# A change to a kernel

A Trainium2 kernel in raw Bass. Each change is traced through the code before it is run; then its result is given, and at the end why.

## The inputs

From the reference program:

~~~python
kernel_name = 'mk_adaln_ffn_d1_seqx_r8_1971d6'
~~~

The reference program's inputs, by name, type and shape:

~~~text
x: float32 [32, 128, 128]
fside_BxS_0: float32 [32, 128]
itok_BxSxS_0_4: int32 [32, 128, 128]
fside_BxSxS_0: float32 [32, 128, 128]
cond_2048: float32 [32, 256]
mask_BxS_ff1: float32 [32, 128]
mask_BxS_ff0: float32 [32, 128]
L0_cond_init_mem: float32 [1, 128]
L0_cond_w_qin: float32 [128, 128]
L0_cond_b_qin: float32 [128]
L0_cond_w_pl: float32 [128, 128]
L0_cond_b_pl: float32 [128]
L0_cond_w_pc: float32 [128, 128]
L0_cond_b_pc: float32 [128]
L0_cond_w_q: float32 [128, 384]
L0_cond_b_q: float32 [128]
L0_cond_w_k: float32 [128, 384]
L0_cond_b_k: float32 [128]
L0_cond_w_v: float32 [128, 384]
L0_cond_b_v: float32 [128]
L0_cond_w_pk: float32 [128, 128]
L0_cond_b_pk: float32 [128]
L0_cond_w_pv: float32 [128, 128]
L0_cond_b_pv: float32 [128]
L0_cond_w_mu: float32 [128, 256]
L0_cond_b_mu: float32 [128]
L0_cond_w_cb: float32 [128, 256]
L0_cond_b_cb: float32 [128]
L0_ffn_in_proj_w: float32 [384, 128]
L0_ffn_in_proj_b: float32 [384]
L0_ffn_out_proj_w: float32 [128, 128]
L0_ffn_out_proj_b: float32 [128]
L0_ffn_ln1_g: float32 [128]
L0_ffn_ln1_b: float32 [128]
L0_ffn_ln2_g: float32 [128]
L0_ffn_ln2_b: float32 [128]
L0_ffn_w_group: float32 [128, 4]
L0_ffn_b_group: float32 [4]
L0_ffn_w_expert: float32 [4, 128, 2]
L0_ffn_b_expert: float32 [4, 2]
L0_ffn_w1: float32 [8, 128, 256]
L0_ffn_b1: float32 [8, 256]
L0_ffn_w2: float32 [8, 256, 128]
L0_ffn_b2: float32 [8, 128]
~~~

## The kernel

This version passes the check below. Parts that the changes do not touch are left out, as marked.

~~~python
from contextlib import ExitStack
import numpy as np
import concourse.bass as bass
from concourse import mybir
F32 = mybir.dt.float32
BF16 = mybir.dt.bfloat16
I32 = mybir.dt.int32
ALU = mybir.AluOpType
ACT = mybir.ActivationFunctionType
AX_X = mybir.AxisListType.X
B, N, D = 32, 128, 128
TOK = B * N
GB = 4
G = B // GB
GT = GB * N
T_ITER = 4
TYPES = 4
ALPHA = 0.2
BIG = float(2.0 ** 53)
NPART = 3
QK = 2 * TYPES
GROUPS_E, EXPERTS, FF = 4, 8, 256
LOGITS = GROUPS_E + EXPERTS
WCOLS = {}
def _columns():
    at = 0
# ... lines 27 to 40 left out
HEADS = 16
HD = D // HEADS
VW = HD + 1
STRIP = 32
# ... lines 45 to 50 stand in the diff
SLOTS = TILES
COUNTED = 6
FIRST = -((EXPERTS * (N - 1) - COUNTED * GT) // N)
# ... lines 54 to 58 left out
EPS = 1e-5
# ... lines 60 to 67 stand in the diff
    return at
NC = _constants()
WORK = 17024
def shape_constants():
    c = np.zeros((128, NC), np.float32)
# ... lines 73 to 89 stand in the diff
    at["iota"][:] = np.arange(EXPERTS) - EXPERTS
    at["base"][:] = np.arange(EXPERTS) * REGION
    at["half"][:] = -0.5
    at["before"][:] = np.triu(np.ones((128, 128)), 1)
# ... lines 94 to 99 left out
def build(nc, x, xT, adj, mask, weights, rowvecs, consts, ids, w1, w2, b2, out):
    sorted_rows = nc.dram_tensor("sorted_rows", (DUMMY + N, ROW), F32, kind="Internal").ap()
    with ExitStack() as ctx:
        def sb(name, shape, dt=F32):
            return ctx.enter_context(nc.sbuf_tensor(name, shape, dt))
        def sem(name):
            return ctx.enter_context(nc.semaphore(name))
        x_t = sb("x_t", [128, TOK])
        ctx_t = sb("ctx_t", [128, TOK])
# ... lines 109 to 111 left out
        ident_h = sb("ident_h", [128, 128], BF16)
# ... lines 113 to 143 left out
        w_v = A(128, 2, GB, 2, D + QK)
        ck_w2 = A(128, T_ITER * B, TYPES)
        bk_w2 = A(128, T_ITER * B * TYPES)
# ... lines 147 to 149 left out
        w_x = A(128, B, D + TYPES + T_ITER * TYPES)
# ... lines 151 to 153 left out
        logit = A(128, GB, N)
        leaky = A(128, GB, N)
        expo = A(128, GB, N)
        prob = A(128, GB, N)
# ... lines 158 to 165 stand in the diff
        elu_e = sb("elu_e", [128, B])
        elu_s = sb("elu_s", [128, B])
        cmd = sb("cmd", [128, T_ITER, B])
        ck = sb("ck", [128, T_ITER * B])
        cv = sb("cv", [128, T_ITER, B])
        bq_w1 = sb("bq_w1", [128, TYPES])
        query_fold = sb("query_fold", [128, 3, TYPES])
# ... lines 173 to 180 stand in the diff
        inv = sb("inv", [128, GB])
        xc_s = Bf(128, 4, GT)
        v_a = Bf(128, 2, GB, VROW)
        nmp = Bf(128, 2, PER_R, N, dt=BF16)
# ... lines 185 to 239 left out
        turn = sb("turn", [128, EXPERTS])
# ... lines 241 to 270 left out
        def W(name, c=0, n=D):
            a = WCOLS[name][0] + c * D
            return w[:, a:a + n]
        def bias(name):
            a = WCOLS["bias"][0] + BIAS[name]
            return w[:, a:a + 1]
        def C(name):
            a, b = CCOLS[name]
            return cst[:, a:b]
# ... lines 280 to 283 left out
            return ctx.enter_context(nc.psum_tensor(name, shape, dt))
# ... lines 285 to 296 stand in the diff
        ON = SC[:, 3, 0:N]
        Y0, Y1 = ST[:, 0, :], ST[:, 1, :]
        HB = ST[:, 2, 0:D + LOGITS]
        XT = [SC[:, 2, 0:D], SC[:, 1, 0:D]]
        HT = [ST[:, 0, 0:FF], SC[:, 0, 0:FF]]
        YB = [ST[:, 3, 0:D], SC[:, 3, 0:D]]
# ... lines 303 to 307 left out
        (z_chain, cmd_mm, cmd_ready, ck_mm, cv_mm, ck_ready,
         cv_ready, ckw2_ready, bkw2_ready, bqw1_ready, fold_mm, fold_ready, qfold_mm, kbias_mm,
         kbias_ready, qbias_mm, qbias_ready, consts_ready, wx_ready, wv_const) = (sem(n) for n in (
             "z_chain", "cmd_mm", "cmd_ready",
             "ck_mm", "cv_mm", "ck_ready", "cv_ready", "ckw2_ready", "bkw2_ready", "bqw1_ready", "fold_mm",
             "fold_ready", "qfold_mm", "kbias_mm", "kbias_ready", "qbias_mm", "qbias_ready",
             "consts_ready", "wx_ready", "wv_const"))
# ... lines 315 to 324 stand in the diff
        def S(name):
            if name not in sems:
                sems[name] = sem(name)
            return sems[name]
        STEPS = T_ITER * G
# ... lines 330 to 340 left out
        LAST = 6
# ... lines 342 to 351 stand in the diff
            eng.wait_ge(vx_mm, pair + 1)
            bs = slice(2 * pair, 2 * pair + 2)
            vb = V[:, 2 * (pair % 2):2 * (pair % 2) + 2, :]
            copy(vx[:, bs, :], vb[:, :, 0:D])
            copy(qkx[:, bs, :, 0:TYPES], vb[:, :, D:D + TYPES].unsqueeze(2).broadcast_to([128, 2, T_ITER, TYPES]))
            copy(qkx[:, bs, :, TYPES:QK], vb[:, :, D + TYPES:D + TYPES * (1 + T_ITER)]
                 .rearrange("p b (t i) -> p b t i", i=TYPES)).then_inc(read, 1)
        block = ctx.enter_context(nc.Block())
        @block.sync
        def _(sp):
# ... lines 362 to 365 left out
            sp.dma_start(x_t[:, :], xT).then_inc(in_x, 16)
# ... lines 367 to 413 left out
            for r in range(4):
# ... lines 415 to 420 stand in the diff
            pool.tensor_copy(w_x[:, :, D:D + TYPES],
                             query_fold[:, 0, :].unsqueeze(1).broadcast_to([128, B, TYPES])).then_inc(wx_ready, 1)
            for t in range(T_ITER):
# ... lines 424 to 429 left out
            def key_columns(t, g):
                pool.tensor_copy(w_v[:, g % 2, :, :, D + TYPES:D + QK],
                                 key_fold[:, 1:3, bass.ds(t, 1), g * GB:(g + 1) * GB, :]
                                 .rearrange("p c t b i -> p (t b) c i")).then_inc(wv_ready, 1)
# ... lines 434 to 436 left out
            for g in range(G):
                pool.wait_ge(vx_act, g + 1)
                pool.wait_ge(vx_dve, g + 1)
# ... lines 440 to 459 stand in the diff
            pool.memset(nmp[:, :, :, :], 0.0).then_inc(S("va_zero"), 1)
            pool.wait_ge(S("va_zero"), 1)
            for par in range(2):
                ones = v_a[:, par, :, 0:HEADS * VW].rearrange("p b (h c) -> p b h c", c=VW)[:, :, :, HD]
                pool.memset(ones, 1.0).then_inc(S("va_ones"), 1)
# ... lines 465 to 468 left out
                pool.tensor_tensor(rstd[:, :], ve[:, :], C("half"), ALU.pow).then_inc(S("rstd_ready"), 1)
            def rows_x1(p):
                pool.wait_ge(S("xn_ready"), p + 1)
                bc = lambda n: R(n).unsqueeze(1).broadcast_to([128, GB, D])
                row = rows[:, p % 2, :, :]
# ... lines 474 to 572 left out
        def _(pe):
            flat = "p a n -> p (a n)"
            pe.wait_ge(in_w, 16)
            pe.matmul(U[:, 0:B], W("qin"), w[:, WCOLS["fside"][0]:WCOLS["fside"][1]], start=True, stop=True)\
# ... lines 577 to 592 stand in the diff
                mm = pe.matmul(U[:, TYPES * c:TYPES * (c + 1)], W("wq", c),
                               w[:, WCOLS["w1t"][0]:WCOLS["w1t"][1]], start=True, stop=True)
            mm.then_inc(qfold_mm, 1)
# ... lines 596 to 604 stand in the diff
                if g >= 2:
                    pe.wait_ge(pl_done, g - 1)
                pe.matmul(TB[g % 2][:, :, :].rearrange(flat), W("pl"), x_t[:, g * GT:(g + 1) * GT],
                          start=True, stop=True).then_inc(pl_mm, 1)
            pe.wait_ge(wx_ready, 1 + T_ITER)
            pe.wait_ge(wv_const, 4)
            for b in range(B):
                if b % 2 == 0 and b >= GB:
                    pe.wait_ge(vx_act if b % GB == 0 else vx_dve, b // GB)
                mm = pe.matmul(V[:, b % GB, 0:D + TYPES * (1 + T_ITER)], x_t[:, b * N:(b + 1) * N], w_x[:, b, :],
# ... lines 615 to 737 stand in the diff
                    .then_inc(S("cond_mm"), 1)
            def query(g, out):
                pe.wait_ge(S("cond_ready"), g + 1)
                pe.matmul(out, W("wi", 0), xc_s[:, g % 4, :], start=True, stop=True).then_inc(S("query_mm"), 1)
            def key(g, out):
                pe.wait_ge(S("cond_ready"), g + 1)
                pe.matmul(out, W("wi", 1), xc_s[:, g % 4, :], start=True, stop=True).then_inc(S("key_mm"), 1)
            def value(g, out):
                for b in range(GB):
                    mm = pe.matmul(out[:, b * N:(b + 1) * N], xc_s[:, g % 4, b * N:(b + 1) * N], W("wi", 2),
                                   start=True, stop=True)
                mm.then_inc(S("value_mm"), 1)
            def scores(v):
                g, b = divmod(v, GB)
                if b == 0:
# ... lines 753 to 760 stand in the diff
                                   k_m[at, g % 2, :, b * N:(b + 1) * N], start=True, stop=True)
                    if r % 2:
                        mm.then_inc(S("s_mm"), 1)
            def turned_scores(v):
# ... lines 765 to 773 left out
                for r in range(ROWS_R):
                    at = slice(STRIP * r, STRIP * (r + 1))
                    mm = pe.matmul(ST[:, r, :], ones_h[at, :], rhs_m[at, v % 2, :], start=False, stop=True)
                    if r % 2:
                        mm.then_inc(S("st_mm"), 1)
            def turn_tops(v):
                pe.wait_ge(S("parts_chain"), 4 * (v + 1))
                for i in range(PER_R):
                    mm = pe.transpose(MT[:, i * N:(i + 1) * N], nmp[:, v % 2, i, :], ident_h[:, :])
# ... lines 783 to 942 left out
            for k in range(SLOTS + LAST - 1):
# ... lines 944 to 961 left out
                if 0 <= t < SLOTS:
# ... lines 963 to 971 left out
                    for f in range(2):
                        mm = pe.matmul(HT[t % 2][:, f * N:(f + 1) * N], w1_r[:, t % 4, f * 128:(f + 1) * 128],
                                       xt_s[:, t % 2, :], start=True, stop=True)
                    mm.then_inc(S("ht_mm"), 1)
                if k < SLOTS:
# ... lines 977 to 984 left out
# ... lines 985 to 991 stand in the diff
# ... lines 992 to 996 left out
            dve.tensor_scalar(q_base[:, :], elu_s[:, :], -1.0, None, ALU.add).then_inc(z_chain, 1)
# ... lines 998 to 1005 left out
            dve.tensor_copy(ident_h[:, :], C("ident")).then_inc(consts_ready, 1)
# ... lines 1007 to 1020 left out
            for i in range(TYPES):
                dve.tensor_scalar(penalty[:, :, i, :], adjs, float(i + 1), -BIG, ALU.not_equal, ALU.mult)\
                    .then_inc(pen_done, 1)
# ... lines 1024 to 1032 stand in the diff
            for pair in range(1, B // 2, 2):
                vx_out(dve.tensor_copy, dve, vx_dve, pair)
            def pl_times_pc(s, g):
                dve.wait_ge(pc_done, s + 1)
                dve.scalar_tensor_tensor(plpc[:, g % 2, :], PC[:, :], bias("pc"), pl_t[:, g * GT:(g + 1) * GT],
                                         ALU.add, ALU.mult).then_inc(plpc_done, 1)
# ... lines 1039 to 1050 left out
            def score_columns(s, t, g):
                dve.wait_ge(v_done, s + 1)
                dve.tensor_tensor(qk[:, :, :], V[:, :, D:D + QK],
# ... lines 1054 to 1146 stand in the diff
                dst = v_a[:, g % 2, :, 0:HEADS * VW].rearrange("p b (h c) -> p b h c", c=VW)
                for b in range(GB):
                    op = dve.tensor_tensor(dst[:, b, :, 0:HD],
                                           src[:, b * N:(b + 1) * N].rearrange("p (h c) -> p h c", c=HD),
                                           R("iv").rearrange("p (h c) -> p h c", c=HD), ALU.add)
                op.then_inc(S("value_ready"), 1)
# ... lines 1153 to 1199 left out
                dve.scalar_tensor_tensor(C("gdir"), Y1[:, 0:LOGITS], -1.0 / D, gsum[:, 0, :], ALU.mult, ALU.add)\
# ... lines 1201 to 1204 left out
                dve.tensor_scalar(gsum[:, 0, :], C("gdir"), bias("bo"), None, ALU.mult).then_inc(S("gate_consts"), 1)
# ... lines 1206 to 1234 left out
            def route(p, links):
                bc = lambda ap, n: ap.unsqueeze(2).broadcast_to([128, GB, n])
                per_batch = lambda ap, n: ap.unsqueeze(1).broadcast_to([128, GB, n])
                for n in links:
# ... lines 1239 to 1248 left out
                        op = dve.scalar_tensor_tensor(pick[:, :, :], dg[:, :, :], 0.0, per_batch(C("pref"), 4),
                                                      ALU.is_equal, ALU.mult)
# ... lines 1251 to 1268 left out
                        op = dve.tensor_tensor(oh_h[:, :, :], per_batch(C("iota"), EXPERTS), bc(ev[:, :], EXPERTS),
                                               ALU.is_equal)
# ... lines 1271 to 1290 left out
                    elif n == 21:
                        op = dve.tensor_reduce(slot[:, :], rk2[:, :, :], AX_X, ALU.add)
                    else:
                        op = dve.tensor_copy(slot_i[:, p % 2, :], slot[:, :])
# ... lines 1295 to 1301 stand in the diff
            dve.memset(cs_h[:, :], 0.0).then_inc(S("cs_zero"), 1)
# ... lines 1303 to 1345 left out
                then(dve.tensor_tensor(pad_at[:, :], cnt[:, :], C("base"), ALU.add))
# ... lines 1347 to 1457 left out
        def _(act):
            act.wait_ge(z_chain, 3)
            act.activation(elu_e[:, :], elu_n[:, :], ACT.Exp).then_inc(z_chain, 1)
# ... lines 1461 to 1473 stand in the diff
                    .then_inc(fold_ready if c < 2 else msg_evac, 1)
            act.wait_ge(qfold_mm, 1)
            act.activation(query_fold[:, :, :].rearrange("p c i -> p (c i)"), U[:, 0:3 * TYPES], ACT.Copy)\
                .then_inc(S("u_out"), 1)
            for g in range(G):
                act.wait_ge(pl_mm, g + 1)
                act.activation(pl_t[:, g * GT:(g + 1) * GT], TB[g % 2][:, :, :].rearrange("p a n -> p (a n)"),
                               ACT.Identity, bias=bias("pl")).then_inc(pl_done, 1)
            for pair in range(0, B // 2, 2):
                vx_out(act.copy, act, vx_act, pair)
            def probabilities_out(s):
                act.wait_ge(pt_done, s + 1)
                act.activation(prob_t[:, :, :], PT[:, :, :], ACT.Copy).then_inc(pt_evac, 1)
            def message_out(s, t, g):
                act.wait_ge(msg_done, s + 1)
                for b in range(GB):
                    scale = cv[:, bass.ds(t, 1), g * GB + b:g * GB + b + 1].rearrange("p t b -> p (t b)")
                    op = act.activation(msg_s[:, b * N:(b + 1) * N], M[:, b, :], ACT.Copy, scale=scale)
                op.then_inc(msg_evac, 1)
# ... lines 1493 to 1503 stand in the diff
                    act.wait_ge(pt_done, s)
# ... lines 1505 to 1518 stand in the diff
                    act.activation(ctx_t[:, g * GT:(g + 1) * GT], U[:, :], ACT.Identity, bias=bias("mu"))\
                        .then_inc(S("u_out"), 1)
                else:
                    act.wait_ge(ctx_done, G + s)
# ... lines 1523 to 1550 stand in the diff
            def query_out(g, src):
                act.wait_ge(S("query_mm"), g + 1)
                act.activation(q_s[:, g % 2, :], src, ACT.Identity, scale=float(HD) ** -0.5, bias=iq_s[:, :])\
                    .then_inc(S("query_ready"), 1)
            def key_out(g, src):
                act.wait_ge(S("key_mm"), g + 1)
                act.activation(k_s[:, g % 2, :], src, ACT.Identity, bias=bias("ik")).then_inc(S("key_ready"), 1)
            def mask_queries(g):
                act.wait_ge(S("query_ready"), g + 1)
# ... lines 1560 to 1691 left out
    qt, bqt, wes = a["fside_BxSxS_0"], a["mask_BxS_ff0"], a["cond_2048"]
# ... lines 1693 to 1724 left out
~~~

## The check

Each version is built for the chip and then run in the instruction-level simulator with its race detector on. The run must end, and the outputs must be finite and agree with the reference within bounds. A version can fail by a data race, a semaphore race, a deadlock, NaN or inf, wrong values, a read of memory that it has not written, or a refusal by the build. The simulator fills memory that was never written with NaN and refuses most reads of bytes that still belong to an earlier tile.

## Change 1, to the kernel above

~~~diff
--- before.py
+++ after.py
@@ -45,6 +45,7 @@
 ROWS_R = D // STRIP
 PER_R = HEADS // ROWS_R
 VROW = 192
+VPITCH = 176
 REGION = TOK + N
 ROW = 260
 TILES = TOK // N + EXPERTS - 1
@@ -60,8 +61,7 @@
 CCOLS = {}
 def _constants():
     at = 0
-    for name, n in (("ident", 128), ("gdir", LOGITS), ("ones", 128), ("kmask", 4), ("qind", 4), ("isq", 4), ("isk", 4),
-                    ("hmask", PER_R), ("pref", 4), ("iota", 8), ("base", 8), ("half", 4), ("before", 128),
+    for name, n in (("ident", 128), ("gdir", LOGITS), ("ones", 128), ("hmask", PER_R), ("pref", 4), ("iota", 8), ("base", 8), ("half", 4), ("before", 128),
                     ("start", 32), ("upto", 64), ("tile", 40), ("less", NPART - 1)):
         CCOLS[name] = (at, at + n)
         at += n
@@ -73,17 +73,6 @@
     at = {n: c[:, a:b] for n, (a, b) in CCOLS.items()}
     at["ident"][:] = np.eye(128)
     at["ones"][:] = 1.0
-    for row in range(128):
-        b, r = divmod(row, 32)
-        part, j = divmod(r, QK)
-        if part >= NPART:
-            continue
-        if j < TYPES:
-            at["qind"][row, j] = 1.0
-            at["isq"][row, b] = 1.0
-        else:
-            at["kmask"][row, j - TYPES] = 1.0
-            at["isk"][row, b] = 1.0
     for p in range(128):
         at["hmask"][p, p // HD % PER_R] = 1.0
     at["pref"][:] = np.arange(GROUPS_E, 0, -1)
@@ -158,8 +147,8 @@
         prob_t = A(128, GB, N)
         msg_s = A(128, GT)
         ctx_raw = A(128, GT)
-        t_rhs = sb("t_rhs", [128, TYPES, N], BF16)
-        t_lhs = sb("t_lhs", [128, GB, N], BF16)
+        spread = sb("spread", [128, 1 + TYPES, GB, STRIP], BF16)
+        turned = sb("turned", [128, 1 + TYPES, N], BF16)
         q_base = sb("q_base", [128, B])
         elu_z = sb("elu_z", [128, B])
         elu_n = sb("elu_n", [128, B])
@@ -173,8 +162,7 @@
         qbias = sb("qbias", [128, TYPES])
         qk = sb("qk", [128, GB, QK])
         res1 = sb("res1", [128, GB, QK])
-        parts = sb("parts", [128, GB, 32], BF16)
-        sel_s = sb("sel_s", [128, N], BF16)
+        parts = sb("parts", [128, GB, NPART, QK], BF16)
         neg_top = sb("neg_top", [128, GB])
         shift = sb("shift", [128, GB])
         total = sb("total", [128, GB])
@@ -285,12 +273,14 @@
         SC = bank("SC", [128, ROWS_R, GT])
         ST = bank("ST", [128, ROWS_R, GT])
         four = lambda ap: ap.rearrange("p (a n) -> p a n", a=4)
-        T0, T1 = four(SC[:, 0, :]), four(SC[:, 1, :])
-        V = SC[:, 2:4, :].rearrange("p r (a c) -> p (r a) c", c=256)
-        PC, PT, M, U = ST[:, 0, :], four(ST[:, 1, :]), four(ST[:, 2, :]), ST[:, 3, :]
-        TB = [T0, T1]
-        SEL = PT[:, 0, 0:N // 2].bitcast(BF16)
-        X0, X1 = SC[:, 2, :], SC[:, 3, :]
+        TB = [four(SC[:, b, :]) for b in range(GB)]
+        wide_v = ST[:, 0:2, :].rearrange("p r c -> p (r c)")
+        V = wide_v[:, 0:GB * VPITCH].rearrange("p (a c) -> p a c", c=VPITCH)
+        SEL = wide_v[:, GB * VPITCH:2 * GT].bitcast(BF16)
+        PT = M = four(ST[:, 2, :])
+        PC = U = ST[:, 3, :]
+        M0, PT0, PC0 = four(SC[:, 2, :]), four(SC[:, 3, :]), ST[:, 2, :]
+        X0, X1 = ST[:, 0, :], ST[:, 1, :]
         OT = SC[:, 0, :]
         OQ = SC[:, 1, :]
         MT = SC[:, 2, 0:GT // 2].bitcast(BF16)
@@ -315,10 +305,10 @@
         pl_mm, pl_done, vx_mm, vx_act, vx_dve, pen_done = (sem(n) for n in (
             "pl_mm", "pl_done", "vx_mm", "vx_act", "vx_dve", "pen_done"))
         (pc_done, plpc_done, wv_ready, v_done, qk_done, hi_done, res1_done, mid_done, parts_done,
-         v_evac, sel_done, sel_copied, ops_done, t_done, red_done, top_done, shift_done, leaky_done, exp_done,
+         v_evac, sel_done, sel_copied, placed, t_done, red_done, top_done, shift_done, leaky_done, exp_done,
          inv_done, prob_done, pt_done, pt_evac, msg_done, msg_evac, mu_done, ctx_done) = (sem(n) for n in (
              "pc_done", "plpc_done", "wv_ready", "v_done", "qk_done", "hi_done", "res1_done", "mid_done",
-             "parts_done", "v_evac", "sel_done", "sel_copied", "ops_done", "t_done", "red_done",
+             "parts_done", "v_evac", "sel_done", "sel_copied", "placed", "t_done", "red_done",
              "top_done", "shift_done", "leaky_done", "exp_done", "inv_done", "prob_done", "pt_done",
              "pt_evac", "msg_done", "msg_evac", "mu_done", "ctx_done"))
         sems = {}
@@ -342,10 +332,11 @@
         def rounds(eng, step):
             with eng.Fori(0, T_ITER - 1) as t:
                 for g in range(G):
-                    step(t, g, True, True)
+                    step(t, g)
             for g in range(G):
-                s = (T_ITER - 1) * G + g
-                step(T_ITER - 1, g, s + 1 < STEPS, s + 2 < STEPS)
+                step(T_ITER - 1, g)
+        def ahead(t, g, k):
+            return not isinstance(t, int) or t * G + g + k < STEPS
         def after(t, g, k):
             return t + (g + k) // G, (g + k) % G
         def vx_out(copy, eng, read, pair):
@@ -415,6 +406,12 @@
                 sp.wait_ge(S(f"sent{r}"), 16 * len(range(r, SLOTS, 4)))
         @block.gpsimd
         def _(pool):
+            pool.memset(spread[:, :, :, :], 0.0).then_inc(S("spread_ready"), 1)
+            pool.wait_ge(S("spread_ready"), 1)
+            rows_of = lambda ap: ap[:, :, :, 0:NPART * QK].rearrange("p k b (n j) -> p k b n j", j=QK)
+            pool.memset(rows_of(spread)[:, 0, :, :, TYPES], 1.0).then_inc(S("spread_ready"), 1)
+            for i in range(TYPES):
+                pool.memset(rows_of(spread)[:, 1 + i, :, :, i], 1.0).then_inc(S("spread_ready"), 1)
             pool.wait_ge(S("u_out"), 1)
             pool.wait_ge(fold_ready, 2)
             pool.wait_ge(msg_evac, 1)
@@ -440,20 +437,33 @@
                 bs = slice(g * GB, (g + 1) * GB)
                 pool.tensor_tensor(vx[:, bs, :], vx[:, bs, :], R("bv").unsqueeze(1).broadcast_to([128, GB, D]), ALU.add)\
                     .then_inc(S("vx_ready"), 1)
-            pool.wait_ge(v_done, 1)
-            key_columns(0, 2)
+            def place(s):
+                if not (isinstance(s, int) and s == 0):
+                    pool.wait_ge(sel_done, s)
+                pool.wait_ge(parts_done, s + 1)
+                queries = parts[:, :, :, 0:TYPES]
+                pool.tensor_tensor(rows_of(spread)[:, 0, :, :, 0:TYPES], queries, queries, ALU.max).then_inc(placed, 1)
+                pool.tensor_copy(rows_of(spread)[:, 1:1 + TYPES, :, :, TYPES],
+                                 parts[:, :, :, TYPES:QK].rearrange("p b n i -> p i b n")).then_inc(placed, 1)
+            pool.wait_ge(S("spread_ready"), 2 + TYPES)
+            place(0)
+            for k in range(2, 5):
+                pool.wait_ge(v_done, k - 1)
+                key_columns(0, k)
+                place(k - 1)
             def masked_context(s, t, g):
                 pool.wait_ge(S("u_out"), s + 2)
                 cols = slice(g * GT, (g + 1) * GT)
                 pool.tensor_tensor(ctx_t[:, cols], ctx_raw[:, :], mask_b[:, cols], ALU.mult).then_inc(ctx_done, 1)
-            def step(t, g, front, ahead):
+            def step(t, g):
                 s = t * G + g
-                last_round = isinstance(t, int) and t == T_ITER - 1
-                if not (last_round and s + 3 >= STEPS):
-                    pool.wait_ge(v_done, s + 2)
-                    key_columns(*after(t, g, 3))
-                if not last_round:
+                if ahead(t, g, 5):
+                    pool.wait_ge(v_done, s + 4)
+                    key_columns(*after(t, g, 5))
+                if not isinstance(t, int):
                     masked_context(s, t, g)
+                if ahead(t, g, 4):
+                    place(s + 4)
             rounds(pool, step)
             pool.wait_ge(ctx_done, STEPS)
             pool.memset(v_a[:, :, :, :], 0.0).then_inc(S("va_zero"), 1)
@@ -577,16 +587,16 @@
                 .then_inc(z_chain, 1)
             pe.wait_ge(z_chain, 6)
             for t in range(T_ITER):
-                mm = pe.matmul(M[:, t, 0:B], W("qt", t), q_base[:, :], start=True, stop=True)
+                mm = pe.matmul(M0[:, t, 0:B], W("qt", t), q_base[:, :], start=True, stop=True)
             mm.then_inc(cmd_mm, 1)
             pe.wait_ge(cmd_ready, T_ITER)
             cmds = cmd[:, :, :].rearrange("p t b -> p (t b)")
-            pe.matmul(PT[:, 0, :], W("pk"), cmds, start=True, stop=True).then_inc(ck_mm, 1)
+            pe.matmul(PT0[:, 0, :], W("pk"), cmds, start=True, stop=True).then_inc(ck_mm, 1)
             pe.matmul(U[:, 0:N], W("pv"), cmds, start=True, stop=True).then_inc(cv_mm, 1)
             pe.wait_ge(in_w2, 16)
             pe.wait_ge(ckw2_ready, 1)
             folds = ck_w2[:, :, :].rearrange("p a i -> p (a i)")
-            for c, bk in enumerate((T0, T1, M)):
+            for c, bk in enumerate((TB[0], TB[1], M0)):
                 pe.matmul(bk[:, :, :].rearrange(flat), W("wk", c), folds, start=True, stop=True).then_inc(fold_mm, 1)
             pe.wait_ge(cv_ready, 1)
             for c in range(3):
@@ -596,9 +606,9 @@
             pe.wait_ge(in_c, 16)
             pe.wait_ge(ck_ready, 1)
             pe.wait_ge(bkw2_ready, 1)
-            pe.matmul(PT[:, :, :].rearrange(flat), C("ones"), bk_w2[:, :], start=True, stop=True).then_inc(kbias_mm, 1)
+            pe.matmul(PT0[:, :, :].rearrange(flat), C("ones"), bk_w2[:, :], start=True, stop=True).then_inc(kbias_mm, 1)
             pe.wait_ge(bqw1_ready, 1)
-            pe.matmul(PC[:, 0:TYPES], C("ones"), bq_w1[:, :], start=True, stop=True).then_inc(qbias_mm, 1)
+            pe.matmul(PC0[:, 0:TYPES], C("ones"), bq_w1[:, :], start=True, stop=True).then_inc(qbias_mm, 1)
             pe.wait_ge(in_x, 16)
             pe.wait_ge(fold_ready, 2)
             for g in range(G):
@@ -615,123 +625,130 @@
                                start=True, stop=True)
                 if b % 2:
                     mm.then_inc(vx_mm, 1)
-            def pc(s, g):
+            def pc(s, g, evac):
                 pe.wait_ge(ctx_done, s + 1)
-                pe.wait_ge(plpc_done, s)
+                if not (isinstance(s, int) and s == 0):
+                    pe.wait_ge(plpc_done, s)
+                pe.wait_ge(S("u_out"), evac)
                 pe.matmul(PC[:, :], W("pc"), ctx_t[:, g * GT:(g + 1) * GT], start=True, stop=True).then_inc(pc_done, 1)
-            def v_context(s, g, b):
+            def v_product(s, g):
                 pe.wait_ge(wv_ready, s + 1)
-                pe.wait_ge(qk_done, s)
-                pe.wait_ge(v_evac, s)
-                pe.matmul(V[:, b, 0:D + QK], ctx_t[:, g * GT + b * N:g * GT + (b + 1) * N],
-                          w_v[:, g % 2, b, 0, :], start=b % 2 == 0, stop=False)
-            def v_product(s, g):
+                if not (isinstance(s, int) and s == 0):
+                    pe.wait_ge(qk_done, s)
+                    pe.wait_ge(v_evac, s)
+                for b in range(GB):
+                    pe.matmul(V[:, b, 0:D + QK], ctx_t[:, g * GT + b * N:g * GT + (b + 1) * N],
+                              w_v[:, g % 2, b, 0, :], start=b in (0, 3), stop=False)
                 pe.wait_ge(plpc_done, s + 1)
                 for b in range(GB):
                     mm = pe.matmul(V[:, b, 0:D + QK], plpc[:, g % 2, b * N:(b + 1) * N],
-                                   w_v[:, g % 2, b, 1, :], start=False, stop=b % 2 == 1)
+                                   w_v[:, g % 2, b, 1, :], start=False, stop=b in (2, 3))
                 mm.then_inc(v_done, 1)
-            def sel(s):
-                pe.wait_ge(parts_done, s + 1)
-                if not (isinstance(s, int) and s < 2):
-                    pe.wait_ge(pt_evac, s - 1)
-                pe.transpose(SEL, parts[:, :, :].rearrange("p b r -> p (b r)"), ident_h[:, :]).then_inc(sel_done, 1)
-            def penalties(s, g, bs):
-                for b in bs:
-                    pe.wait_ge(red_done, s * GB + max(b - 1, 0))
-                    pe.matmul(TB[b % 2][:, :, :].rearrange(flat), ident_h[:, :],
+            def turn_parts(s):
+                pe.wait_ge(placed, 2 * s + 2)
+                if not (isinstance(s, int) and s == 0):
+                    pe.wait_ge(sel_copied, s)
+                for k in range(1 + TYPES):
+                    mm = pe.transpose(SEL[:, k * N:(k + 1) * N], spread[:, k, :, :].rearrange("p b r -> p (b r)"),
+                                      ident_h[:, :])
+                mm.then_inc(sel_done, 1)
+            def penalties(s, g):
+                if not (isinstance(s, int) and s == 0):
+                    pe.wait_ge(red_done, s)
+                for b in range(GB):
+                    pe.matmul(TB[b].rearrange(flat), ident_h[:, :],
                               penalty[:, g * GB + b, :, :].rearrange("p i m -> p (i m)"), start=True, stop=False)
-            def score_products(s, bs):
-                for b in bs:
-                    pe.matmul(TB[b % 2][:, :, :].rearrange(flat), t_lhs[:, b, :],
-                              t_rhs[:, :, :].rearrange("p i m -> p (i m)"), start=False, stop=True).then_inc(t_done, 1)
-            def first_scores(s, g):
-                pe.wait_ge(ops_done, s + 1)
-                score_products(s, (0, 1))
-            def last_scores(s, g):
-                pe.wait_ge(S("lhs_done"), s + 1)
-                for b in (2, 3):
-                    penalties(s, g, (b,))
-                    score_products(s, (b,))
+            def score_products(s):
+                pe.wait_ge(sel_copied, s + 1)
+                for b in range(GB):
+                    at = slice(STRIP * b, STRIP * (b + 1))
+                    mm = pe.matmul(TB[b].rearrange(flat), turned[at, 0, :],
+                                   turned[at, 1:1 + TYPES, :].rearrange("p i m -> p (i m)"), start=False, stop=True)
+                mm.then_inc(t_done, 1)
             def turn(s):
                 pe.wait_ge(prob_done, s + 1)
-                pe.wait_ge(sel_copied, STEPS if isinstance(s, int) and s + 1 == STEPS else s + 2)
+                pe.wait_ge(msg_evac, s + 1)
                 for b in range(GB):
                     mm = pe.transpose(PT[:, b, :], prob[:, b, :], C("ident"))
                 mm.then_inc(pt_done, 1)
             def message(s, g):
                 pe.wait_ge(pt_evac, s + 1)
                 pe.wait_ge(v_evac, s + 1)
-                pe.wait_ge(msg_evac, s + 1)
                 for b in range(GB):
                     mm = pe.matmul(M[:, b, :], v_s[:, g % 4, b, :], prob_t[:, b, :], start=True, stop=True)
                 mm.then_inc(msg_done, 1)
             def update_context(s, g):
                 pe.wait_ge(S("u_out"), s + 1)
+                pe.wait_ge(plpc_done, s + 5 if not isinstance(s, int) else min(s + 5, STEPS))
                 pe.matmul(U[:, :], W("mu", 0), ctx_t[:, g * GT:(g + 1) * GT], start=True, stop=False)
             def update_message(s, g):
                 pe.wait_ge(msg_evac, s + 2)
                 pe.matmul(U[:, :], W("mu", 1), msg_s[:, :], start=False, stop=True).then_inc(mu_done, 1)
             pe.wait_ge(qbias_ready, 1)
             pe.wait_ge(kbias_ready, 1)
-            pc(0, 0)
+            pc(0, 0, 1)
             pe.wait_ge(S("wv_query"), 2)
             pe.wait_ge(vx_act, B // GB)
             pe.wait_ge(vx_dve, B // GB)
-            for b in range(GB):
-                v_context(0, 0, b)
             v_product(0, 0)
-            pc(1, 1)
-            pe.wait_ge(consts_ready, 2)
-            sel(0)
-            for b in range(GB):
-                v_context(1, 1, b)
+            pc(1, 1, 1)
             v_product(1, 1)
+            pe.wait_ge(consts_ready, 1)
+            turn_parts(0)
+            pc(2, 2, 1)
             pe.wait_ge(pl_done, G)
             pe.wait_ge(pen_done, TYPES)
-            penalties(0, 0, (0, 1))
-            first_scores(0, 0)
-            last_scores(0, 0)
-            pe.wait_ge(sel_copied, 1)
-            sel(1)
-            penalties(1, 1, (0, 1))
-            pc(2, 2)
-            def step(t, g, front, ahead):
-                s, n, m = t * G + g, (g + 1) % G, (g + 2) % G
+            pe.wait_ge(msg_evac, 1)
+            penalties(0, 0)
+            score_products(0)
+            v_product(2, 2)
+            turn_parts(1)
+            pc(3, 3, 1)
+            penalties(1, 1)
+            score_products(1)
+            v_product(3, 3)
+            turn_parts(2)
+            pc(4, 4, 1)
+            turn(0)
+            message(0, 0)
+            penalties(2, 2)
+            turn_parts(3)
+            def step(t, g):
+                s = t * G + g
                 last_round = isinstance(t, int)
-                if front:
-                    first_scores(s + 1, n)
-                turn(s)
-                if front:
-                    last_scores(s + 1, n)
-                if last_round and g == G - 2:
-                    query(0, PC)
+                if ahead(t, g, 2):
+                    score_products(s + 2)
+                update_context(s, g)
+                update_message(s, g)
+                if ahead(t, g, 1):
+                    turn(s + 1)
+                if ahead(t, g, 4):
+                    v_product(s + 4, (g + 4) % G)
+                if ahead(t, g, 5):
+                    pc(s + 5, (g + 5) % G, s + 2)
+                if last_round and g == G - 4:
                     pe.wait_ge(v_evac, STEPS)
                     pe.wait_ge(qk_done, STEPS)
+                    pe.wait_ge(S("u_out"), STEPS - G + 2)
+                    cond(0, X0)
+                if last_round and g == G - 3:
+                    pe.wait_ge(sel_copied, STEPS)
+                    query(0, X1)
                     key(0, X0)
-                    value(0, X1)
+                if last_round and g == G - 2:
+                    pe.wait_ge(S("key_ready"), 1)
+                    value(0, X0)
+                    pe.wait_ge(S("query_ready"), 1)
+                    pe.wait_ge(S("u_out"), STEPS - G + 3)
+                    cond(1, X1)
                 if last_round and g == G - 1:
                     scores(0)
-                if ahead:
-                    for b in range(GB):
-                        v_context(s + 2, m, b)
-                    v_product(s + 2, m)
-                message(s, g)
-                if not (last_round and s + 3 >= STEPS):
-                    pc(s + 3, (g + 3) % G)
-                if ahead:
-                    sel(s + 2)
-                if ahead:
-                    penalties(s + 2, m, (0, 1))
-                update_context(s, g)
-                if last_round and g == G - 3:
-                    pe.wait_ge(plpc_done, STEPS)
-                    pe.wait_ge(S("u_out"), STEPS - G + 2)
-                    cond(0, PC)
-                if last_round and g == G - 1:
-                    pe.wait_ge(S("u_out"), STEPS - G + 3)
-                    cond(1, PC)
-                update_message(s, g)
+                if ahead(t, g, 1):
+                    message(s + 1, (g + 1) % G)
+                if ahead(t, g, 3):
+                    penalties(s + 3, (g + 3) % G)
+                if ahead(t, g, 4):
+                    turn_parts(s + 4)
             def cond(g, out):
                 pe.matmul(out, W("cb", 0), x_t[:, g * GT:(g + 1) * GT], start=True, stop=False)
                 pe.matmul(out, W("cb", 1), ctx_t[:, g * GT:(g + 1) * GT], start=False, stop=True)\
@@ -753,8 +770,7 @@
                     pe.wait_ge(S("query_ready"), g + 1)
                     pe.wait_ge(S("km_ready"), PER_R * (g + 1))
                 if v == 0:
-                    pe.wait_ge(red_done, STEPS * GB)
-                    pe.wait_ge(S("value_ready"), 1)
+                    pe.wait_ge(red_done, STEPS)
                 for r in range(ROWS_R):
                     at = slice(STRIP * r, STRIP * (r + 1))
                     mm = pe.matmul(SC[:, r, :], q_s[at, g % 2, b * N:(b + 1) * N],
@@ -985,7 +1001,6 @@
                     pe.transpose(XT[k % 2], tile_s[:, k % RING, 0:D], C("ident")).then_inc(S("xt_mm"), 1)
         @block.vector
         def _(dve):
-            dve.memset(parts[:, :, :], 0.0).then_inc(consts_ready, 1)
             dve.wait_ge(in_w, 16)
             dve.wait_ge(z_chain, 1)
             dve.tensor_scalar(elu_z[:, :], U[:, 0:B], bias("qin"), None, ALU.add).then_inc(z_chain, 1)
@@ -1024,9 +1039,9 @@
                 if i == 1:
                     dve.wait_ge(kbias_mm, 1)
                     dve.tensor_copy(kbias[:, :, :, :].rearrange("p t b i -> p (t b i)"),
-                                    PT[:, :, :].rearrange("p a n -> p (a n)")).then_inc(kbias_ready, 1)
+                                    PT0[:, :, :].rearrange("p a n -> p (a n)")).then_inc(kbias_ready, 1)
                     dve.wait_ge(qbias_mm, 1)
-                    dve.tensor_copy(qbias[:, :], PC[:, 0:TYPES]).then_inc(qbias_ready, 1)
+                    dve.tensor_copy(qbias[:, :], PC0[:, 0:TYPES]).then_inc(qbias_ready, 1)
             dve.wait_ge(in_mask, 16)
             dve.wait_ge(pen_done, TYPES)
             dve.tensor_scalar(ctx_t[:, :], mask_b[:, :], bias("init"), None, ALU.mult).then_inc(ctx_done, G)
@@ -1054,93 +1069,67 @@
                                   qkx[:, g * GB:(g + 1) * GB, bass.ds(t, 1), :].rearrange("p b t j -> p (b t) j"),
                                   ALU.add).then_inc(qk_done, 1)
                 dve.wait_ge(qk_done, s + 1)
-                dve.tensor_copy(parts[:, :, 0:QK], qk[:, :, :]).then_inc(hi_done, 1)
+                if not (isinstance(s, int) and s == 0):
+                    dve.wait_ge(placed, 2 * s)
+                dve.tensor_copy(parts[:, :, 0, :], qk[:, :, :]).then_inc(hi_done, 1)
             def score_parts(s):
                 dve.wait_ge(hi_done, s + 1)
-                dve.tensor_tensor(res1[:, :, :], qk[:, :, :], parts[:, :, 0:QK], ALU.subtract).then_inc(res1_done, 1)
+                dve.tensor_tensor(res1[:, :, :], qk[:, :, :], parts[:, :, 0, :], ALU.subtract).then_inc(res1_done, 1)
                 dve.wait_ge(res1_done, s + 1)
-                dve.tensor_copy(parts[:, :, QK:2 * QK], res1[:, :, :]).then_inc(mid_done, 1)
+                dve.tensor_copy(parts[:, :, 1, :], res1[:, :, :]).then_inc(mid_done, 1)
                 dve.wait_ge(mid_done, s + 1)
-                dve.tensor_tensor(parts[:, :, 2 * QK:3 * QK], res1[:, :, :], parts[:, :, QK:2 * QK], ALU.subtract)\
+                dve.tensor_tensor(parts[:, :, 2, :], res1[:, :, :], parts[:, :, 1, :], ALU.subtract)\
                     .then_inc(parts_done, 1)
             def v_out(s, g):
                 dve.tensor_tensor(v_s[:, g % 4, :, :], V[:, :, 0:D], vx[:, g * GB:(g + 1) * GB, :], ALU.add)\
                     .then_inc(v_evac, 1)
-            def score_rows(s):
-                dve.wait_ge(sel_done, s + 1)
-                if not (isinstance(s, int) and s == 0):
-                    dve.wait_ge(S("lhs_done"), s)
-                dve.tensor_copy(sel_s[:, :], SEL).then_inc(sel_copied, 1)
-            def score_operands(s):
-                dve.wait_ge(sel_copied, s + 1)
-                if not (isinstance(s, int) and s == 0):
-                    dve.wait_ge(t_done, s * GB)
-                for i in range(TYPES):
-                    dve.tensor_scalar(t_rhs[:, i, :], sel_s[:, :], C("kmask")[:, i:i + 1], C("qind")[:, i:i + 1],
-                                      ALU.mult, ALU.add)
-                for b in range(GB // 2):
-                    op = dve.tensor_scalar(t_lhs[:, b, :], sel_s[:, :], C("isq")[:, b:b + 1], C("isk")[:, b:b + 1],
-                                           ALU.mult, ALU.add)
-                op.then_inc(ops_done, 1)
-            def leaky_out(s, h):
-                bs = slice(2 * h, 2 * h + 2)
-                dve.wait_ge(red_done, s * GB + 2 * h + 2)
-                dve.scalar_tensor_tensor(leaky[:, bs, :], logit[:, bs, :], ALPHA, logit[:, bs, :], ALU.mult, ALU.max)\
+            def scores_out(s):
+                dve.wait_ge(t_done, s + 1)
+                dve.tensor_reduce(logit[:, :, :], SC[:, :, :].rearrange("p b (i m) -> p b m i", i=TYPES), AX_X, ALU.max)\
+                    .then_inc(red_done, 1)
+                dve.wait_ge(red_done, s + 1)
+                dve.tensor_reduce(neg_top[:, :], logit[:, :, :], AX_X, ALU.max, negate=True).then_inc(top_done, 1)
+                dve.scalar_tensor_tensor(leaky[:, :, :], logit[:, :, :], ALPHA, logit[:, :, :], ALU.mult, ALU.max)\
                     .then_inc(leaky_done, 1)
-            def scores_max(s, h):
-                for b in (2 * h, 2 * h + 1):
-                    dve.wait_ge(t_done, s * GB + b + 1)
-                    dve.tensor_reduce(logit[:, b, :], TB[b % 2][:, :, :].rearrange("p i m -> p m i"), AX_X, ALU.max)\
-                        .then_inc(red_done, 1)
-            def top(s, h):
-                bs = slice(2 * h, 2 * h + 2)
-                dve.wait_ge(red_done, s * GB + 2 * h + 2)
-                dve.tensor_reduce(neg_top[:, bs], logit[:, bs, :], AX_X, ALU.max, negate=True).then_inc(top_done, 1)
-            def top_out(s, h):
-                bs = slice(2 * h, 2 * h + 2)
-                dve.wait_ge(top_done, 2 * s + h + 1)
-                dve.scalar_tensor_tensor(shift[:, bs], neg_top[:, bs], ALPHA, neg_top[:, bs], ALU.mult, ALU.min)\
+                dve.wait_ge(top_done, s + 1)
+                dve.scalar_tensor_tensor(shift[:, :], neg_top[:, :], ALPHA, neg_top[:, :], ALU.mult, ALU.min)\
                     .then_inc(shift_done, 1)
-            def scores_out(s):
-                for h in range(2):
-                    scores_max(s, h)
-                    top(s, h)
-                    leaky_out(s, h)
-                    top_out(s, h)
             def inverse(s):
-                dve.wait_ge(exp_done, (s + 1) * GB)
+                dve.wait_ge(exp_done, s + 1)
                 dve.reciprocal(inv[:, :], total[:, :]).then_inc(inv_done, 1)
-            score_columns(0, 0, 0)
-            score_parts(0)
+            def columns(s, t, g):
+                score_columns(s, t, g)
+                score_parts(s)
+            columns(0, 0, 0)
             dve.wait_ge(S("vx_ready"), G)
             v_out(0, 0)
             pl_times_pc(1, 1)
-            score_rows(0)
-            score_operands(0)
-            score_columns(1, 0, 1)
-            score_parts(1)
+            columns(1, 0, 1)
+            v_out(1, 1)
+            pl_times_pc(2, 2)
             scores_out(0)
-            v_out(1, 1)
+            columns(2, 0, 2)
+            v_out(2, 2)
+            pl_times_pc(3, 3)
             inverse(0)
-            score_rows(1)
-            score_operands(1)
-            pl_times_pc(2, 2)
-            def step(t, g, front, ahead):
+            scores_out(1)
+            columns(3, 0, 3)
+            v_out(3, 3)
+            pl_times_pc(4, 4)
+            inverse(1)
+            def step(t, g):
                 s = t * G + g
-                tn, n = after(t, g, 2)
-                if front:
-                    scores_out(s + 1)
-                if ahead:
-                    score_columns(s + 2, tn, n)
-                    score_parts(s + 2)
-                    v_out(s + 2, n)
-                    score_rows(s + 2)
-                if front:
-                    inverse(s + 1)
-                if ahead:
-                    score_operands(s + 2)
-                if not (isinstance(t, int) and s + 3 >= STEPS):
-                    pl_times_pc(s + 3, (g + 3) % G)
+                tn, n = after(t, g, 4)
+                if ahead(t, g, 2):
+                    scores_out(s + 2)
+                if ahead(t, g, 4):
+                    columns(s + 4, tn, n)
+                if ahead(t, g, 5):
+                    pl_times_pc(s + 5, (g + 5) % G)
+                if ahead(t, g, 2):
+                    inverse(s + 2)
+                if ahead(t, g, 4):
+                    v_out(s + 4, n)
             def value_out(g, src):
                 dve.wait_ge(S("value_mm"), g + 1)
                 dve.wait_ge(S("va_ones"), 2)
@@ -1295,7 +1284,7 @@
                     op.then_inc(S("route_chain"), 1)
             rounds(dve, step)
             dve.wait_ge(in_bv, 16)
-            value_out(0, X1)
+            value_out(0, X0)
             dve.tensor_copy(before_h[:, :], C("before")).then_inc(S("halves_ready"), 1)
             dve.tensor_copy(ones_h[:, :], C("ones")).then_inc(S("halves_ready"), 1)
             dve.memset(cs[:, :], 0.0).then_inc(S("cs_zero"), 1)
@@ -1461,13 +1450,13 @@
             act.wait_ge(in_w, 16)
             act.wait_ge(cmd_mm, 1)
             for t in range(T_ITER):
-                act.activation(cmd[:, t, :], M[:, t, 0:B], ACT.Identity, bias=bias(f"qt{t}")).then_inc(cmd_ready, 1)
+                act.activation(cmd[:, t, :], M0[:, t, 0:B], ACT.Identity, bias=bias(f"qt{t}")).then_inc(cmd_ready, 1)
             act.wait_ge(ck_mm, 1)
-            act.activation(ck[:, :], PT[:, 0, :], ACT.Identity, bias=bias("pk")).then_inc(ck_ready, 1)
+            act.activation(ck[:, :], PT0[:, 0, :], ACT.Identity, bias=bias("pk")).then_inc(ck_ready, 1)
             act.wait_ge(cv_mm, 1)
             act.activation(cv[:, :, :].rearrange("p t b -> p (t b)"), U[:, 0:N], ACT.Identity, bias=bias("pv"))\
                 .then_inc(cv_ready, 1)
-            for c, bk in enumerate((T0, T1, M)):
+            for c, bk in enumerate((TB[0], TB[1], M0)):
                 act.wait_ge(fold_mm, c + 1)
                 act.activation(key_fold[:, c, :, :, :].rearrange("p t b i -> p (t b i)"),
                                bk[:, :, :].rearrange("p a n -> p (a n)"), ACT.Copy)\
@@ -1493,11 +1482,12 @@
             def exps(s):
                 if not (isinstance(s, int) and s == 0):
                     act.wait_ge(prob_done, s)
+                act.wait_ge(shift_done, s + 1)
+                act.wait_ge(leaky_done, s + 1)
                 for b in range(GB):
-                    act.wait_ge(shift_done, 2 * s + b // 2 + 1)
-                    act.wait_ge(leaky_done, 2 * s + b // 2 + 1)
-                    act.activation(expo[:, b, :], leaky[:, b, :], ACT.Exp, bias=shift[:, b:b + 1],
-                                   accum_out=total[:, b:b + 1]).then_inc(exp_done, 1)
+                    op = act.activation(expo[:, b, :], leaky[:, b, :], ACT.Exp, bias=shift[:, b:b + 1],
+                                        accum_out=total[:, b:b + 1])
+                op.then_inc(exp_done, 1)
             def probabilities(s):
                 act.wait_ge(inv_done, s + 1)
                 if not (isinstance(s, int) and s == 0):
@@ -1505,14 +1495,11 @@
                 for b in range(GB):
                     op = act.activation(prob[:, b, :], expo[:, b, :], ACT.Copy, scale=inv[:, b:b + 1])
                 op.then_inc(prob_done, 1)
-            def left_operands(s):
-                act.wait_ge(sel_copied, s + 1)
+            def parts_turned(s):
+                act.wait_ge(sel_done, s + 1)
                 if not (isinstance(s, int) and s == 0):
-                    act.wait_ge(t_done, s * GB)
-                for b in range(GB // 2, GB):
-                    op = act.activation(t_lhs[:, b, :], sel_s[:, :], ACT.Identity, scale=C("isq")[:, b:b + 1],
-                                        bias=C("isk")[:, b:b + 1])
-                op.then_inc(S("lhs_done"), 1)
+                    act.wait_ge(t_done, s)
+                act.activation(turned[:, :, :].rearrange("p k m -> p (k m)"), SEL, ACT.Copy).then_inc(sel_copied, 1)
             def context(s, t, g):
                 if isinstance(t, int) and t == T_ITER - 1:
                     act.wait_ge(mu_done, s + 1)
@@ -1523,28 +1510,33 @@
                     act.wait_ge(mu_done, s + 1)
                     act.activation(ctx_raw[:, :], U[:, :], ACT.Identity, bias=bias("mu")).then_inc(S("u_out"), 1)
             act.wait_ge(cv_ready, 1)
-            left_operands(0)
+            parts_turned(0)
+            parts_turned(1)
             exps(0)
-            left_operands(1)
             probabilities(0)
-            def step(t, g, front, ahead):
+            parts_turned(2)
+            probabilities_out(0)
+            exps(1)
+            probabilities(1)
+            def step(t, g):
                 s = t * G + g
-                probabilities_out(s)
-                if front:
-                    exps(s + 1)
+                last_round = isinstance(t, int)
                 message_out(s, t, g)
-                if front:
-                    probabilities(s + 1)
-                if ahead:
-                    left_operands(s + 2)
-                if isinstance(t, int) and g == G - 3:
-                    cond_out(0, PC)
-                if isinstance(t, int) and g == G - 2:
+                if ahead(t, g, 3):
+                    parts_turned(s + 3)
+                context(s, t, g)
+                if ahead(t, g, 1):
+                    probabilities_out(s + 1)
+                if ahead(t, g, 2):
+                    exps(s + 2)
+                    probabilities(s + 2)
+                if last_round and g == G - 4:
+                    cond_out(0, X0)
+                if last_round and g == G - 3:
+                    query_out(0, X1)
                     key_out(0, X0)
-                    query_out(0, PC)
-                if isinstance(t, int) and g == G - 1:
-                    cond_out(1, PC)
-                context(s, t, g)
+                if last_round and g == G - 2:
+                    cond_out(1, X1)
             def cond_out(g, src):
                 act.wait_ge(S("cond_mm"), g + 1)
                 act.activation(xc_s[:, g % 4, :], src, ACT.Identity, bias=bias("cb")).then_inc(S("cond_ready"), 1)
~~~

### Trace

1. Hunks in order.
- VPITCH = 176 is added. The constants kmask, qind, isq and isk go.
- t_rhs, t_lhs and sel_s go. spread and turned arrive, and parts becomes [128, 4, 3, 8].
- PSUM: TB takes all four SC banks. V and SEL share ST banks 0 and 1, PT and M share ST 2, PC and U share ST 3. M0, PT0 and PC0 serve the setup, and X0/X1 are ST 0/1.
- Semaphores: ops_done and lhs_done go, placed and spread_ready arrive. red_done, t_done, exp_done, shift_done and leaky_done now count once per step.
- Pool: fills spread, adds place(s), and runs key_columns five steps ahead.
- PE: pc, v_product, turn_parts, penalties, score_products and the step order are rewritten. The cond/query/key/value positions move.
- DVE: the parts memset goes, scores_out is merged, and columns run four ahead.
- ACT: parts_turned replaces left_operands, and the step order changes.

2. Score algebra. Row n*8+j of strip b in spread slot 0 holds query part j for j<4 and 1.0 at j=4. Slot 1+i holds 1.0 at j=i and key part i at j=4. The product over a strip is the sum over n of q_i + k_i, and rows 24..31 stay zero from the first memset. Increments on spread_ready are 1+1+4 = 6, equal to `2 + TYPES`.

3. New operands. The Pool copy is [128,4,4,3] on both sides, and the max is [128,4,3,4], all in SBUF. No Pool operand is in PSUM. SEL has 1024-704 = 320 words = 640 bf16 = 5*128, which is the size of turned. Each pair of its bf16 columns fills an aligned word.

4. SBUF. Added: 1280+1280+192 bytes. Removed: 1024+1024+256+256, plus 64 of constants. Growth is 128 bytes.

5. V placement. The slots start at columns 0, 176, 352 and 528. The 136-wide outputs end at 135, 311, 487 and 663. Slots 0..2 lie in ST 0 and slot 3 in ST 1. The 148-wide setup outputs end at 499 and 675, so none crosses 512.

6. Written bits. `start=b in (0, 3)` clears each bank once. Slots 1 and 2 then overwrite on clear bits, and the plpc products add. Could a transpose into SEL clear slot 3's bits in mid-group? The Trainium skill's PSUM page says a 2-byte transpose clears its bank's bits. All context and product matmuls of one v_product are adjacent on PE, and turn_parts comes outside them. The group survives.

7. Prologue progress. DVE columns(1) waits placed 2, which place(0) gives after parts_done 1. PE turn_parts(0) gives sel_done 1, ACT parts_turned(0) gives sel_copied 1, and score_products(0) gives t_done 1. place(1) has sel_done 1 and parts_done 2. turn(0) waits prob_done 1, which inverse(0) feeds after pl_times_pc(3), whose pc(3) is already issued. turn_parts(3) needs placed 8, from place(3) with sel_done 3 and parts_done 4. Nothing circles.

8. Middle trip, s=8. update_context waits plpc_done 13, given by pl_times_pc(12) in DVE step 7. pc(13) waits u_out 10 and ctx_done 14. context(8) gives u_out 10, and masked contexts 0..5 give 8+6 = 14. turn_parts(12) waits placed 26, from place(12) after columns(12). It advances.

9. Reuse. v_s slot s%4 is overwritten by v_out(s+4) after v_done s+5. v_product(s+4) follows message(s) on PE, so that read is over. plpc slot (s+5)%2 is covered by the same wait. w_v slot reuse waits v_done s+4, covering v_product(s+3). leaky and shift are rewritten after inverse of the earlier step, which waits exp_done. msg_s is rewritten after context has seen mu_done.

10. Shared ST 2 and ST 3. turn(s) waits msg_evac s+1, the count after message_out(s-1), and message(s) waits pt_evac s+1. U is written after plpc_done, and PC after u_out. These two banks alternate under waits.

11. Last round. At s=28 the waits on v_evac 32 and qk_done 32 free ST 0. At s=29 sel_copied 32 frees ST 1 for query(0, X1), and key(0, X0) follows cond_ready. At s=30 key_ready precedes value(0, X0), and query_ready precedes cond(1, X1). scores(0) waits red_done 32, matching one increment per step. turned_scores' opening waits are left out, so the printed lines do not settle when it may reuse ST 0.

12. Does narrowing V leave two engines in one bank during setup? Before, pitch 256 gave V[0:2] one bank and V[2:4] another. Now V[0], V[1] and V[2] share ST 0. After b=1, vx_mm is 1 and ACT pair 0 reads V[0:2]. PE goes on to b=2 and writes V[2], because `if b % 2 == 0 and b >= GB` imposes no wait at b=2. ACT reads and PE writes ST 0 on the same partitions with no edge between them.

13. A later trip: at b=4 PE waits only vx_act 1 and writes V[0], while DVE pair 1 may still read V[2] in ST 0. At b=6 it waits vx_dve 1 and writes V[2], while ACT pair 2 may read V[0:2]. ACT and DVE are not ordered against each other either. The elements are disjoint, but the PSUM page calls for guarding by bank and quadrant, and disjoint columns still collide.

14. Is it the same in the steady loop? turn_parts(s+4) waits placed, which follows columns. DVE v_out(s+4) comes later, after pl_times_pc and inverse, and reads V[3] in ST 1. PE may be writing SEL in ST 1 then, and ACT parts_turned may be reading it. turn_parts has no v_evac wait for that step. This is a second unordered pair in one bank.

15. Weighing. Counts, algebra, capacities and progress close. The setup access to ST 0 comes first: PE proceeds to V[2] directly after releasing ACT onto V[0:2]. The steady ST 1 overlap follows. Values would be right if only byte overlap were compared, and that is the main route to a pass. With bank conflicts counted as races, the forecast is a data race in the vx phase.

Verdict before the run: it fails with a data race (chance of passing: 45 in 100).

### Result

The version was refused by the build.

~~~text
AssertionError: tensor_tensor on nc.gpsimd: max with in0 dt.bfloat16, in1 dt.bfloat16 and out dt.bfloat16 has no Pool-engine datapath: with a floating-point out the Pool engine runs only pow, or add, subtract and mult on floating-point inputs (neuron-cc: NCC_IBIR766 "the Pool engine only supports pow/add/subtract/mult for float TensorTensor", or NCC_IXCG966 / NCC_IXCG083 when in0 is a 32- or 64-bit integer); use nc.vector.tensor_tensor
  line 1678, in kernel: build(nc, **aps)
  line 407, in build: @block.gpsimd
  line 449, in _: place(0)
  line 445, in place: pool.tensor_tensor(rows_of(spread)[:, 0, :, :, 0:TYPES], queries, queries, ALU.max).then_inc(placed, 1)
~~~

## Trying a fix

The build refuses a Pool `tensor_tensor` with `max` whose two inputs and output are bfloat16: with a floating-point output, Pool runs only `pow`, or `add`, `subtract` and `mult`. The message names line 445, reached from `place(0)` at line 449. There the change added a maximum of `queries` with itself. `queries` is a view of `parts`, and the output is slot 0 of `spread`, both allocated as BF16. Trace step 3 checked the shapes and the memory of this operation, but not the operator. Since max(x, x) is x, the repair has to supply a Pool bfloat16 copy of [128, 4, 3, 4] into the same elements, with its one increment of `placed`. The next statement already copies the keys with `tensor_copy`. Moving the work to DVE would alter the engine order for no gain. No other printed Pool line uses `ALU.max`.

~~~diff
--- before.py
+++ after.py
@@ -443,5 +443,5 @@
                 pool.wait_ge(parts_done, s + 1)
                 queries = parts[:, :, :, 0:TYPES]
-                pool.tensor_tensor(rows_of(spread)[:, 0, :, :, 0:TYPES], queries, queries, ALU.max).then_inc(placed, 1)
+                pool.tensor_copy(rows_of(spread)[:, 0, :, :, 0:TYPES], queries).then_inc(placed, 1)
                 pool.tensor_copy(rows_of(spread)[:, 1:1 + TYPES, :, :, TYPES],
                                  parts[:, :, :, TYPES:QK].rearrange("p b n i -> p i b n")).then_inc(placed, 1)
~~~

The copy writes the same bits to the same places on the same engine, so the refused operator is gone and `placed` still rises by two per step. Shapes and dtypes match on both sides. The patch adds no wait and no space. The remaining risk is a fault that the refusal hid: ACT, DVE and PE share ST 0 during the setup products, and V[3] shares ST 1 with SEL, at disjoint columns without an order. A pass is somewhat likelier than not. Chance of passing: 60 in 100.

The patched version failed with a data race.

~~~text
PsumBankConflict: PSUM bank conflict (core 0): Activation READ(ST) and the earlier PE WRITE(ST) both use PSUM bank 4, partitions 0-31, and nothing orders them: the earlier instruction is PE instruction #26 and engine Activation is only synchronized with PE instructions through #25. Two engines may not access one 2048-byte PSUM bank within the same 32-partition quadrant at the same time, reads included and whether or not their bytes overlap (here partitions 0-127 on PE and 0-127 on Activation): the bank is one single-ported RAM per partition and the hardware does not arbitrate. On trn2 the NEFF runs to completion and NRT reports TRAINIUM_NC_ERROR_TYPE_PSUM_COLLISION (NRT_EXEC_COMPLETED_WITH_ERR, code 1004), a colliding read can return corrupted data and a colliding Activation or DVE write is mostly dropped; measured for every pairing of a PE write, an Activation read or write and a DVE read or write in one block, clean across quadrants and across banks. Order the two with a semaphore wait, or put them on different banks. (neuron-cc's scheduler fences such pairs, in a pass concourse do
~~~

### A second try, on top of the first

The build refusal is gone, and a fault that it hid shows. The message, cut at its end, names bank 4, which is ST 0. Counting the printed PE products gives 23 before the vx loop, so #26 is b=2 and #25 is b=1. `vx_mm` 1 releases ACT onto V[0:2], while PE writes V[2] in the same bank, as trace step 12 found; pitch `VPITCH` set this off. The setup needs two slots per bank. Step 14's ST 1 overlap is mended too: `turn_parts(s)` must follow `v_out(s)`, and `v_product(s)` must follow `parts_turned(s - 1)`. The prologue issues `v_product(k + 1)` before `turn_parts(k)`, so DVE may read V there during the transpose; its order has to become turn k, then product k+1.

~~~diff
--- before.py
+++ after.py
@@ -277,4 +277,5 @@
         wide_v = ST[:, 0:2, :].rearrange("p r c -> p (r c)")
         V = wide_v[:, 0:GB * VPITCH].rearrange("p (a c) -> p a c", c=VPITCH)
+        VX0 = ST[:, 0:2, :].rearrange("p r (a c) -> p (r a) c", c=256)
         SEL = wide_v[:, GB * VPITCH:2 * GT].bitcast(BF16)
         PT = M = four(ST[:, 2, :])
@@ -343,5 +344,5 @@
             eng.wait_ge(vx_mm, pair + 1)
             bs = slice(2 * pair, 2 * pair + 2)
-            vb = V[:, 2 * (pair % 2):2 * (pair % 2) + 2, :]
+            vb = VX0[:, 2 * (pair % 2):2 * (pair % 2) + 2, :]
             copy(vx[:, bs, :], vb[:, :, 0:D])
             copy(qkx[:, bs, :, 0:TYPES], vb[:, :, D:D + TYPES].unsqueeze(2).broadcast_to([128, 2, T_ITER, TYPES]))
@@ -622,5 +623,5 @@
                 if b % 2 == 0 and b >= GB:
                     pe.wait_ge(vx_act if b % GB == 0 else vx_dve, b // GB)
-                mm = pe.matmul(V[:, b % GB, 0:D + TYPES * (1 + T_ITER)], x_t[:, b * N:(b + 1) * N], w_x[:, b, :],
+                mm = pe.matmul(VX0[:, b % GB, 0:D + TYPES * (1 + T_ITER)], x_t[:, b * N:(b + 1) * N], w_x[:, b, :],
                                start=True, stop=True)
                 if b % 2:
@@ -637,4 +638,5 @@
                     pe.wait_ge(qk_done, s)
                     pe.wait_ge(v_evac, s)
+                    pe.wait_ge(sel_copied, s)
                 for b in range(GB):
                     pe.matmul(V[:, b, 0:D + QK], ctx_t[:, g * GT + b * N:g * GT + (b + 1) * N],
@@ -647,4 +649,5 @@
             def turn_parts(s):
                 pe.wait_ge(placed, 2 * s + 2)
+                pe.wait_ge(v_evac, s + 1)
                 if not (isinstance(s, int) and s == 0):
                     pe.wait_ge(sel_copied, s)
@@ -693,7 +696,7 @@
             v_product(0, 0)
             pc(1, 1, 1)
-            v_product(1, 1)
             pe.wait_ge(consts_ready, 1)
             turn_parts(0)
+            v_product(1, 1)
             pc(2, 2, 1)
             pe.wait_ge(pl_done, G)
@@ -702,11 +705,11 @@
             penalties(0, 0)
             score_products(0)
+            turn_parts(1)
             v_product(2, 2)
-            turn_parts(1)
             pc(3, 3, 1)
             penalties(1, 1)
             score_products(1)
+            turn_parts(2)
             v_product(3, 3)
-            turn_parts(2)
             pc(4, 4, 1)
             turn(0)
~~~

The setup pairs now lie in separate banks, guarded by the old counts. In ST 1 each V read ends before the transpose, and each SEL copy ends before the next product. Progress holds: `v_product(3)` needs `sel_copied` 3, which follows `inverse(0)`, and that needs only the earlier `pc(3)`. No space is added. The risk left is the handover of ST 0 and ST 1 to the turned scores, whose opening waits are left out. A pass is likelier than not. Chance of passing: 66 in 100.

The patched version passed the check.

The run confirms the two tries together. The patched version was not run on a chip. The patch cures the fault for the check, but no run tested the ST 1 waits or the new prologue order alone. It gives up the lead of products over transposes there, and the `sel_copied` wait also holds back slots 0 to 2, which lie in ST 0. "that needs only the earlier `pc(3)`" is false: `inverse(0)` also waits `exp_done` 1.

## Why change 1 failed

The message gives the rule for the refusal: Pool runs a floating-point `tensor_tensor` with few operators. Before the change its printed calls kept to add, mult and pow. For the second fault, the Trainium skill's page "PSUM — Partial Sum Buffer" has two engines kept apart by bank and quadrant, whatever bytes they touch. Pitch 256 gave each setup pair its own bank, and `SEL` shared no bank with `V`.

On a chip. The build refuses this version, so no program exists and nothing reaches a chip.

The trace in hindsight. Step 3 fell short. It wrote "the max is [128,4,3,4], all in SBUF" and added "No Pool operand is in PSUM". Shape and memory were checked, but it was assumed without a check that Pool can run `ALU.max` on bf16. The other printed Pool `tensor_tensor` calls use `ALU.add`, `ALU.mult` and `ALU.pow`, so this max was a new operation for that engine and needed its own rule. Step 15 then ranked faults of a running program and left out a refusal that precedes them all.

Step 12 holds: once the refusal was gone, the first try's run stopped on a PE write and an ACT read in ST 0. Step 14 holds by the printed lines and the bank rule, but no run shows that overlap by itself, since the last patch mended it together with the setup. The patched version passed with both mended.

To carry over. When a change puts an elementwise operation on the Pool engine, check the ALU operation together with its input and output dtypes, as well as shape and memory. By the message, a floating-point `tensor_tensor` there may be only pow, add, subtract or mult. When a change packs PSUM views more tightly, list anew which engines share each bank within one 32-partition quadrant, and order every such pair even where the columns are disjoint, or give the two separate banks.
